# A change to a kernel

A Trainium2 kernel in raw Bass. Each change is traced through the code before it is run; then its result is given, and at the end why.

## The inputs

The reference program's inputs, by name, type and shape:

~~~text
L0_attn_x: float32 [4, 512, 128]
L0_attn_Wq: float32 [128, 128]
L0_attn_bq: float32 [128]
L0_attn_Wk: float32 [128, 128]
L0_attn_bk: float32 [128]
L0_attn_Wv: float32 [128, 128]
L0_attn_bv: float32 [128]
L0_attn_Wl: float32 [128, 128]
L0_attn_bl: float32 [128]
L0_attn_Wo: float32 [128, 128]
L0_attn_bo: float32 [128]
L0_ffn_W_r: float32 [128, 128]
L0_ffn_W_k: float32 [128, 128]
L0_ffn_W_v: float32 [128, 128]
L0_ffn_mu_r: float32 [128]
L0_ffn_mu_k: float32 [128]
~~~

## The kernel

This version passes the check below. Parts that the changes do not touch are left out, as marked.

~~~python
import concourse.bass as bass
from concourse import mybir
from contextlib import ExitStack
def sandwich_kernel(nc, x, Wq, bq, Wk, bk, Wv, bv, Wl, bl, Wo, bo, W_r, W_k, W_v, mu_r, mu_k, out):
    fp32 = mybir.dt.float32
    bf16 = mybir.dt.bfloat16
    u32 = mybir.dt.uint32
    ALU = mybir.AluOpType
    ACT = mybir.ActivationFunctionType
    AX = mybir.AxisListType
    ds = bass.ds
    NB, T, E = x.shape
    H = 16
    D = E // H
    P = 128
    NT = T // P
    GH = 4
    NG = H // GH
    BLK = NG * NT
    LEAD = 6
    PARTS = 3
    ROWS = PARTS * PARTS * D
    KEXP = ROWS + PARTS
    PAD = 64
    QUAD = 32
    SCALE = float(D) ** -0.5
    EPS = 1e-5
    MINUS_ONES = 0xBF80BF80
    ctx = ExitStack()
    with ctx:
        def sb(name, shape, dt=fp32):
            return ctx.enter_context(nc.sbuf_tensor(name, shape, dt))
        def pb(name, shape, dt=fp32):
            return ctx.enter_context(nc.psum_tensor(name, shape, dt))
# ... lines 35 to 41 stand in the diff
        WQ, WK, WV, WL, WO, WR, WKF, WVF = range(8)
        w_T = sb("w_T", [P, 5, E])
        T_WK, T_WV, T_WR, T_WKF, T_WVF = range(5)
        w_kl = sb("w_kl", [P, 2, E])
        vec = sb("vec", [P, 8])
        V_BQ, V_BK, V_BV, V_BL, V_MR, V_MK = range(6)
        b_kl = sb("b_kl", [P, 2])
        bvl_wide = sb("bvl_wide", [P, P])
        bo_row = sb("bo_row", [1, E])
        ones_row = sb("ones_row", [1, P])
        bout = sb("bout", [P, NT, E])
        neghalf = sb("neghalf", [P, NT])
        eps = sb("eps", [P, NT])
        one = sb("one", [P, 1])
# ... lines 56 to 58 left out
        warm = sb("warm", [P, T], bf16)
        x_all = sb("x_all", [P, NB, NT * E])
        st_x = sb("st_x", [P, NB, NT, 6])
        mv_x = sb("mv_x", [P, NB, NT, 2])
        ve_x = sb("ve_x", [P, NB, NT])
        rs_x = sb("rs_x", [P, NB, NT])
        xh = sb("xh", [P, NB, NT, E])
        xhT = sb("xhT", [P, 2, T])
        qf = sb("qf", [P, T])
        qr = sb("qr", [P, T])
        qp = sb("qp", [P, 2, PARTS, T], bf16)
        kf = sb("kf", [P, T])
        kr = sb("kr", [P, T])
        kp = sb("kp", [P, 2, PARTS, T], bf16)
        v_st = sb("v_st", [P, NB, NT * H * D])
        QS = [sb(f"QS{g}", [P, GH, T], bf16) for g in range(NG)]
        KS = [sb(f"KS{g}", [P, GH, T], bf16) for g in range(NG)]
        Vg = sb("Vg", [P, NG, NT, GH, QUAD])
# ... lines 77 to 79 left out
        mm = sb("mm", [P, P], bf16)
        mmT = sb("mmT", [PARTS * MC, P], bf16)
        pT = sb("pT", [P, 2, GH, T])
        o_sb = sb("o_sb", [P, T])
        rsum = sb("rsum", [P, NT, GH])
        oq = sb("oq", [P, NT, H, D])
# ... lines 86 to 101 left out
        x1h = sb("x1h", [P, NT, E])
        xs = sb("xs", [P, 1 + T])
        dx = sb("dx", [P, T])
        xr = sb("xr", [P, T])
        xk = sb("xk", [P, T])
        krelu = sb("krelu", [P, T])
        kact = sb("kact", [P, T])
        er = sb("er", [P, NT * E])
        rr = sb("rr", [P, NT * E])
        f_sb = sb("f_sb", [P, NT, E])
# ... lines 112 to 117 left out
        zf = sb("zf", [P, NT, E])
        out_sb = sb("out_sb", [P, NT, E])
        w_mix = sb("w_mix", [P, 5, E])
        w_cen = sb("w_cen", [P, 2, E])
        st_w = sb("st_w", [P, 2, 6])
        mv_w = sb("mv_w", [P, 2, 2])
        psA = pb("psA", [P, 2, 2, T])
        psB = pb("psB", [P, 2, T])
        psO = pb("psO", [P, T])
        psM = pb("psM", [P, T])
        psM_b = psM[:, :].bitcast(bf16)
        s_vec = sem("s_vec")
        s_w = [sem(f"s_w{i}") for i in range(8)]
        s_xin = [sem(f"s_xin{b}") for b in range(NB)]
# ... lines 132 to 134 left out
        s_pad = sem("s_pad")
        s_wt = sem("s_wt")
        s_wtc = sem("s_wtc")
        s_wkl = sem("s_wkl")
        s_wklc = sem("s_wklc")
        s_bkl = sem("s_bkl")
        s_bklc = sem("s_bklc")
        s_wide = sem("s_wide")
        s_bo = sem("s_bo")
        s_boc = sem("s_boc")
        x_st = sem("x_st")
# ... lines 146 to 151 stand in the diff
        q_tak = sem("q_tak")
        q_r1 = sem("q_r1")
        q_p1 = sem("q_p1")
        q_p2 = sem("q_p2")
        k_rdy = sem("k_rdy")
        k_tak = sem("k_tak")
        k_r1 = sem("k_r1")
        k_p1 = sem("k_p1")
        k_p2 = sem("k_p2")
        v_rdy = sem("v_rdy")
        v_tak = sem("v_tak")
        q_wr = [sem(f"q_wr{b}") for b in range(NB)]
        k_wr = [sem(f"k_wr{b}") for b in range(NB)]
        ld = [sem(f"ld{g}") for g in range(NG)]
        LW = 1 + PARTS
# ... lines 167 to 257 left out
        z_bank = {"on": (psA[:, 0, 0, :], psA[:, 0, 1, :]), "oT": (psA[:, 1, 0, :], psA[:, 1, 1, :]),
                  "y": (psB[:, 0, :], psB[:, 1, :]), "x1T": (psM[:, :], psO[:, :])}
        z_bank.update({"r": z_bank["on"], "kf": z_bank["oT"], "f": z_bank["y"]})
# ... lines 261 to 264 left out
        JOBS = [("F", "on-1", on_tak, NG, 0), ("M", "m1", m_tak, NG, 2), ("F", "oT", oT_tak, 1, 0),
                ("F", "y", y_tak, 1, 0), ("N", "on0", on_tak, NG, 1), ("M", "m2", m_tak, NG, 3),
                ("F", "x1T", x1T_tak, 1, 0), ("N", "on1", on_tak, NG, 2), ("M", "m3", m_tak, NG, 4),
                ("F", "r", r_tak, 1, 0), ("F", "kf", kf_tak, 1, 0), ("F", "f", f_tak, 1, 0),
                ("L", "m4", m_tak, NG, 5), ("N", "on2", on_tak, NG, 3)]
        PE_AT = {"on-1": (2, 1), "m1": (2, 4), "oT": (3, 0), "y": (3, 3), "on0": (5, 1), "m2": (6, 2),
                 "x1T": (8, 4), "on1": (9, 1), "m3": (10, 3), "r": (10, 4), "kf": (11, 3),
                 "f": (13, 0), "m4": (14, 3), "on2": (15, 0)}
        ACT_AT = {"o-1": (1, 1), "m1": (3, 0), "oT": (3, 1), "o0": (5, 0), "m2": (7, 0), "x1T": (9, 0),
                  "o1": (9, 0), "m3": (10, 1), "r": (11, 0), "kf": (12, 0), "o2": (13, 0),
# ... lines 275 to 280 left out
        def job_before(b, job, first, last):
# ... lines 282 to 285 left out
            _, _, taken, a, c = have[at - 1]
            return taken, b * a + c
# ... lines 288 to 290 left out
        def score_bank(n, i, last):
            if last and n >= TAIL and i >= 2:
                return psA[:, 0, i - 2, :]
            return psB[:, i % 2, :]
        block = ctx.enter_context(nc.Block())
        @block.sync
        def _(sp):
            def load_x(b):
# ... lines 299 to 317 stand in the diff
                    write_k(b, i)
            def load_q(b, g):
                src = q_scr[ds(b, 1), :, :, GH * g:GH * (g + 1), :]
                sp.dma_start(QS[g][0:ROWS, :, :].rearrange("p h n -> p (h n)"),
                             src.rearrange("a i d h n -> (a i d) (h n)").unsqueeze(1)
                             .broadcast_to([PARTS * D, PARTS, GH * T])).then_inc(ld[g], 16)
            def load_k(b, g):
                src = k_scr[ds(b, 1), :, :, GH * g:GH * (g + 1), :]
# ... lines 326 to 332 stand in the diff
                             mmT[:, :]).then_inc(m_in, 16)
            def store(b):
# ... lines 335 to 356 stand in the diff
            for b in range(1, NB):
                sp.wait_ge(q_wr[b], 16 * PARTS)
                sp.wait_ge(k_wr[b], 16 * PARTS)
            def batch(b, first, last):
                for g in range(NG):
                    if g < NG - 1 or not last:
                        put_maxima(b * NG + (g + 1), (g + 1) % NG)
                    if not last:
                        sp.wait_ge(b_rdy, b * (BLK * GH) + GH * NT * (g + 1))
                        load_q(b + 1, g)
                        load_k(b + 1, g)
# ... lines 368 to 370 left out
            with sp.Fori(1, NB - 1) as i:
                batch(i, False, False)
            batch(NB - 1, False, True)
            for u in range(2):
                sp.wait_ge(z_out, u + 1)
                sp.dma_start(out[NB - 1, z_cols(u), :].rearrange("(t p) c -> p t c", p=P),
                             out_sb[:, HALF * u:HALF * (u + 1), :]).then_inc(z_wr, 16)
            sp.wait_ge(out_wr, 16 * (NB - 1))
            sp.wait_ge(z_wr, 16 * 2)
        @block.gpsimd
        def _(pool):
            steps = [0]
            def link(ins):
                steps[0] += 1
                ins.then_inc(s_const, 1)
                pool.wait_ge(s_const, steps[0])
            link(nc.gpsimd.memset(ident[:, :], 0.0))
            link(nc.gpsimd.affine_select(out=ident[:, :], in_=ident[:, :], compare_op=ALU.not_equal,
# ... lines 389 to 392 left out
            link(last)
            def copy(dst, src, free):
                return nc.gpsimd.tensor_tensor(dst, src, one[:, :].broadcast_to([P, free]), ALU.mult)
            def rstd_x(b):
                pool.wait_ge(x_st, (b + 1) * (2 * NT))
                nc.gpsimd.tensor_tensor(ve_x[:, b, :], mv_x[:, b, :, 1], eps[:, :],
                                        ALU.add).then_inc(x_ve, 1)
                pool.wait_ge(x_ve, b + 1)
                nc.gpsimd.tensor_tensor(rs_x[:, b, :], ve_x[:, b, :], neghalf[:, :],
                                        ALU.pow).then_inc(x_rs, 1)
            def scale_and_shift(b, stats, mv, ve, rs, nm, nb, v_sem, r_sem, m_sem, b_sem):
                pool.wait_ge(stats, (b + 1) * (2 * NT))
                nc.gpsimd.tensor_tensor(ve[:, :], mv[:, :, 1], eps[:, :], ALU.add).then_inc(v_sem, 1)
                nc.gpsimd.tensor_tensor(nm[:, :], mv[:, :, 0], minus[:, :], ALU.mult).then_inc(m_sem, 1)
# ... lines 407 to 410 left out
                nc.gpsimd.tensor_tensor(nb[:, :], nm[:, :], rs[:, :], ALU.mult).then_inc(b_sem, 1)
            def split_qk(b):
                for full, rest, parts, taken, r1, p2 in ((qf, qr, qp, q_tak, q_r1, q_p2),
                                                         (kf, kr, kp, k_tak, k_r1, k_p2)):
                    pool.wait_ge(taken, b * 2 + 2)
                    pool.wait_ge(p2, b)
                    nc.gpsimd.tensor_tensor(rest[:, :], full[:, :], parts[:, b % 2, 0, :],
                                            ALU.subtract).then_inc(r1, 1)
                for rest, parts, p1, p2 in ((qr, qp, q_p1, q_p2), (kr, kp, k_p1, k_p2)):
                    pool.wait_ge(p1, b + 1)
                    nc.gpsimd.tensor_tensor(parts[:, b % 2, 2, :], rest[:, :], parts[:, b % 2, 1, :],
                                            ALU.subtract).then_inc(p2, 1)
            def v_group(b, g, first):
                if not first:
                    pool.wait_ge(pv_done, b * BLK + (NT * (g + 1) - BLK))
                v = v_st[:, ds(b, 1), :].rearrange("p a (t h d) -> p (a t) h d", t=NT, h=H)
                nc.gpsimd.tensor_tensor(Vg[:, g, :, :, 0:D], v[:, :, GH * g:GH * (g + 1), :],
                                        one[:, :].unsqueeze(2).unsqueeze(3).broadcast_to([P, NT, GH, D]),
                                        ALU.mult).then_inc(vg_rdy, 1)
            def split_maxima(n, g):
# ... lines 431 to 434 left out
                copy(mm[:, 0:MC], m, MC).then_inc(m_p0, 1)
                pool.wait_ge(m_p0, n + 1)
                nc.gpsimd.tensor_tensor(r, m, mm[:, 0:MC], ALU.subtract).then_inc(m_r1, 1)
                pool.wait_ge(m_r1, n + 1)
                copy(mm[:, MC:2 * MC], r, MC).then_inc(m_p1, 1)
                pool.wait_ge(m_p1, n + 1)
                nc.gpsimd.tensor_tensor(mm[:, 2 * MC:3 * MC], r, mm[:, MC:2 * MC],
                                        ALU.subtract).then_inc(m_p2, 1)
            def pad(g):
# ... lines 444 to 463 stand in the diff
            split_qk(2)
            split_maxima(0, 0)
            split_qk(3)
            def batch(b, first, last):
                if not first:
                    v_group(b, NG - 1, False)
                split_maxima(b * NG + 1, 1)
# ... lines 471 to 494 left out
            def normalise_rows(e, src, dst, rs, nb, shifts, done, before):
# ... lines 496 to 498 left out
                nc.gpsimd.tensor_tensor(idle_p[:, :], one[:, :], one[:, :], ALU.mult)
                for t in range(NT):
                    last = nc.gpsimd.tensor_scalar(dst[:, t, :], src[:, t, :], rs[:, t:t + 1],
                                                   nb[:, t:t + 1], ALU.mult, ALU.add)
                last.then_inc(done, 1)
            def add_x(e):
                pool.wait_ge(y_z, e + 1)
                nc.gpsimd.tensor_tensor(x1[:, :, :].rearrange("p t c -> p (t c)"),
                                        x_all[:, ds(e, 1), :].rearrange("p a n -> p (a n)"),
                                        zy[:, :, :].rearrange("p t c -> p (t c)"),
                                        ALU.add).then_inc(x1_rdy, 1)
            def subtract_previous(e):
                pool.wait_ge(x1T_tak, e + 1)
                nc.gpsimd.tensor_tensor(dx[:, :], xs[:, 1:1 + T], xs[:, 0:T],
                                        ALU.subtract).then_inc(d_rdy, 1)
            def add_one(e):
                pool.wait_ge(r_tak, e + 1)
                nc.gpsimd.tensor_tensor(rr[:, :], er[:, :], one[:, :].broadcast_to([P, NT * E]),
                                        ALU.add).then_inc(r_add, 1)
            def square(e):
                pool.wait_ge(kf_tak, e + 1)
                nc.gpsimd.tensor_tensor(kact[:, :], krelu[:, :], krelu[:, :],
                                        ALU.mult).then_inc(ka_rdy, 1)
            def finish(e):
# ... lines 523 to 527 left out
                nc.gpsimd.tensor_tensor(out_sb[:, :, :], x1[:, :, :], zf[:, :, :],
                                        ALU.add).then_inc(out_rdy, 1)
            batch(0, True, False)
            with pool.Fori(1, NB - 1) as i:
                batch(i, False, False)
            batch(NB - 1, False, True)
            def z_rstd(u, stats, mv, ve, rs, v_sem, r_sem):
                h = slice(HALF * u, HALF * (u + 1))
                pool.wait_ge(stats, 2 * HALF * (u + 1))
                nc.gpsimd.tensor_tensor(ve[:, h], mv[:, h, 1], eps[:, h], ALU.add).then_inc(v_sem, 1)
# ... lines 538 to 542 left out
                z_rstd(u, z_1st, mv_1, ve_1, rs_1, z_1ve, z_1rs)
            for u in range(2):
                pool.wait_ge(z_relu, u + 1)
                nc.gpsimd.tensor_tensor(kact[:, z_cols(u)], krelu[:, z_cols(u)], krelu[:, z_cols(u)],
                                        ALU.mult).then_inc(z_ka, 1)
            for u in range(2):
                z_rstd(u, z_fst, mv_f, ve_f, rs_f, z_fve, z_frs)
        @block.scalar
# ... lines 551 to 560 stand in the diff
                    act.wait_ge(v_rdy, b - 1)
                nc.scalar.copy(xhT[:, b % 2, :], psB[:, 0, :]).then_inc(xT_tak, 1)
            def take_parts(b, ps, full, parts, bias, ready, r1, taken, written):
                act.wait_ge(ready, b + 1)
                if b >= 1:
                    act.wait_ge(r1, b)
                if b >= 2:
                    act.wait_ge(written[b - 2], 16 * PARTS)
                nc.scalar.activation(full[:, :], ps[:, :], ACT.Identity, bias=bias).then_inc(taken, 1)
                nc.scalar.activation(parts[:, b % 2, 0, :], ps[:, :], ACT.Identity,
                                     bias=bias).then_inc(taken, 1)
            def take_q(b):
                take_parts(b, psO, qf, qp, vec[:, V_BQ:V_BQ + 1], q_rdy, q_r1, q_tak, q_wr)
            def take_k(b):
                take_parts(b, psM, kf, kp, b_kl[:, 0:1], k_rdy, k_r1, k_tak, k_wr)
            def second_part(b, rest, parts, r1, p1):
                act.wait_ge(r1, b + 1)
                nc.scalar.copy(parts[:, b % 2, 1, :], rest[:, :]).then_inc(p1, 1)
# ... lines 579 to 598 stand in the diff
            last.then_inc(s_boc, 1)
            def take_first_maxima(_):
                take_maxima(0, psB[:, 0, :].bitcast(bf16))
            def second_q(b):
# ... lines 603 to 613 stand in the diff
                if later(n):
                    act.wait_ge(on_rdy, n)
                nc.scalar.copy(o_sb[:, :], psO[:, :]).then_inc(o_tak, 1)
            def take_oT(e):
                act.wait_ge(oT_rdy, e + 1)
                nc.scalar.copy(oT[:, :], psM[:, :]).then_inc(oT_tak, 1)
            def take_x1T(e):
                act.wait_ge(x1T_rdy, e + 1)
                nc.scalar.copy(xs[:, 1:1 + T], psM[:, :]).then_inc(x1T_tak, 1)
            def take_kf(e):
                act.wait_ge(kf_rdy, e + 1)
                nc.scalar.activation(krelu[:, :], psM[:, :], ACT.Relu).then_inc(kf_tak, 1)
            def take_r(e):
                act.wait_ge(r_rdy, e + 1)
                nc.scalar.activation(er[:, :], psM[:, :], ACT.Exp, scale=-1.0).then_inc(r_tak, 1)
            def exponentials(b, n, i, last):
# ... lines 630 to 632 left out
                nc.scalar.activation(pT[:, n % 2, i, :], score_bank(n, i, last), ACT.Exp,
                                     scale=SCALE).then_inc(e_rdy, 1)
# ... lines 635 to 664 left out
            for u in range(2):
                act.wait_ge(z_oT, u + 1)
                nc.scalar.copy(oT[:, z_cols(u)], z_bank["oT"][u][:, z_cols(u)]).then_inc(z_oTc, 1)
# ... lines 668 to 671 left out
            def z_take_r(u):
                act.wait_ge(z_r, u + 1)
                nc.scalar.activation(er[:, z_cols(u)], z_bank["r"][u][:, z_cols(u)], ACT.Exp,
                                     scale=-1.0).then_inc(z_er, 1)
            def z_add_one(u):
                act.wait_ge(z_er, u + 1)
                nc.scalar.activation(rr[:, z_cols(u)], er[:, z_cols(u)], ACT.Identity,
                                     bias=one[:, :]).then_inc(z_add, 1)
            def z_take_k(u):
                act.wait_ge(z_kf, u + 1)
                nc.scalar.activation(krelu[:, z_cols(u)], z_bank["kf"][u][:, z_cols(u)],
# ... lines 683 to 691 left out
            for u in range(2):
                act.wait_ge(z_fst, 2 * HALF * (u + 1))
                for t in z_tiles(u):
                    last = nc.scalar.activation(zf[:, t, :], f_sb[:, t, :], ACT.Identity, scale=-1.0,
                                                bias=mv_f[:, t, 0:1])
                last.then_inc(z_fc, 1)
        @block.vector
        def _(dve):
            def tile_stats(src, st, s, tiles):
                for t in tiles:
                    nc.vector.bn_stats(st[:, t, :], src(t)).then_inc(s[0], 1)
            def stats(src, st, mv, s, left=range(NT)):
                tile_stats(src, st, s, left)
# ... lines 705 to 708 left out
            def x_stats(b):
                dve.wait_ge(s_xin[b], 16)
                stats(lambda t: x_all[:, b, E * t:E * (t + 1)], st_x[:, b, :, :], mv_x[:, b, :, :], (x_st, b))
            def x_normalise(b):
                dve.wait_ge(x_rs, b + 1)
                for t in range(NT):
                    last = nc.vector.tensor_scalar(xh[:, b, t, :], x_all[:, b, E * t:E * (t + 1)],
# ... lines 716 to 749 stand in the diff
                    dve.wait_ge(m_p2, group - 1)
                c = NT * h + 2 * u
                nc.vector.tensor_reduce(out=mx[:, g % 2, c:c + 2], in_=psA[:, u, :, :],
                                        axis=AX.X, op=ALU.max).then_inc(a_max, 1)
            def normalise(n, g, oq_read):
                dve.wait_ge(on_rdy, n + 1)
                o = psM[:, :].rearrange("p (t h c) -> p t h c", t=NT, h=GH)
                nc.vector.reciprocal(rsum[:, :, :], o[:, :, :, D]).then_inc(o_rec, 1)
                dve.wait_ge(o_rec, n + 1)
                if oq_read is not None:
                    dve.wait_ge(oT_rdy, oq_read)
                nc.vector.tensor_tensor(oq[:, :, GH * g:GH * (g + 1), :], o[:, :, :, 0:D],
                                        rsum[:, :, :].unsqueeze(3).broadcast_to([P, NT, GH, D]),
                                        ALU.mult).then_inc(on_tak, 1)
# ... lines 764 to 769 stand in the diff
                                        bout[:, :, :].rearrange("p t c -> p (t c)"),
                                        ALU.add).then_inc(y_tak, 1)
                dve.wait_ge(y_tak, e + 1)
            def y_stats(e, first):
                src, to = (lambda t: ysb[:, t, :]), (y_st, e)
                if first:
                    tile_stats(src, st_y, to, range(HALF))
                else:
                    stats(src, st_y, mv_y, to, range(HALF, NT))
            def x1_stats(e, first):
                src, to = (lambda t: x1[:, t, :]), (x1_st, e)
                if first:
                    dve.wait_ge(x1_rdy, e + 1)
                    tile_stats(src, st_1, to, range(HALF))
                else:
                    stats(src, st_1, mv_1, to, range(HALF, NT))
            def mix(e, dst, mu, s):
                dve.wait_ge(d_rdy, e + 1)
                nc.vector.scalar_tensor_tensor(out=dst[:, :], in0=dx[:, :], scalar=vec[:, mu:mu + 1],
                                               in1=xs[:, 0:T], op0=ALU.mult, op1=ALU.add).then_inc(s, 1)
            def take_f(e):
                dve.wait_ge(f_rdy, e + 1)
                dve.wait_ge(r_rec, (e + 1) * NT)
                nc.vector.tensor_tensor(f_sb[:, :, :].rearrange("p t c -> p (t c)"), psM[:, :],
                                        er[:, :], ALU.mult).then_inc(f_tak, 1)
                dve.wait_ge(f_tak, e + 1)
            def f_stats(e, first):
                src, to = (lambda t: f_sb[:, t, :]), (f_st, e)
                if first:
                    tile_stats(src, st_f, to, range(HALF))
                else:
                    stats(src, st_f, mv_f, to, range(HALF, NT))
            def sigmoid_part(e, t):
                dve.wait_ge(r_add, e + 1)
                nc.vector.reciprocal(er[:, E * t:E * (t + 1)], rr[:, E * t:E * (t + 1)])\
# ... lines 805 to 816 left out
            def last_weights():
                for i, (mu, w) in enumerate(((V_MR, T_WR), (V_MK, T_WKF))):
                    nc.vector.tensor_scalar(w_mix[:, 2 * i, :], w_T[:, w, :], vec[:, mu:mu + 1], None,
                                            ALU.mult).then_inc(z_w, 1)
                nc.vector.tensor_scalar(w_mix[:, 4, :], w_T[:, T_WVF, :], -1.0, None,
                                        ALU.mult).then_inc(z_w, 1)
# ... lines 823 to 826 left out
                for i, w in enumerate((T_WR, T_WKF)):
                    nc.vector.tensor_tensor(w_mix[:, 2 * i + 1, :], w_T[:, w, :], w_mix[:, 2 * i, :],
                                            ALU.subtract).then_inc(z_w, 1)
# ... lines 830 to 833 left out
                for i in range(2):
                    nc.vector.tensor_scalar(w_cen[:, i, :], rows[i], mv_w[:, i, 0:1], None,
                                            ALU.subtract).then_inc(z_c, 1)
# ... lines 837 to 868 left out
            def z_normalise(u):
# ... lines 870 to 872 left out
                nc.vector.reciprocal(rsum[:, h, :], o[:, :, :, D]).then_inc(z_rec, 1)
                dve.wait_ge(z_rec, u + 1)
                nc.vector.tensor_tensor(oq[:, h, GH * (NG - 1):H, :], o[:, :, :, 0:D],
                                        rsum[:, h, :].unsqueeze(3).broadcast_to([P, HALF, GH, D]),
                                        ALU.mult).then_inc(z_oq, 1)
            def z_stats(u, src, st, mv, s):
                for t in z_tiles(u):
                    nc.vector.bn_stats(st[:, t, :], src(t)).then_inc(s, 1)
# ... lines 881 to 888 left out
            def z_scale_add(u, src, rs, other, dst, scales, done):
                dve.wait_ge(scales, u + 1)
                for t in z_tiles(u):
                    last = nc.vector.scalar_tensor_tensor(out=dst[:, t, :], in0=src(t),
                                                          scalar=rs[:, t:t + 1], in1=other(t),
                                                          op0=ALU.mult, op1=ALU.add)
                last.then_inc(done, 1)
            def z_take_x1(u):
                z_scale_add(u, z_y(u), rs_y, lambda t: x_all[:, e, E * t:E * (t + 1)], x1, z_yrs, z_x1)
# ... lines 898 to 902 left out
            def z_normalise_x1(u):
                dve.wait_ge(z_1rs, u + 1)
                for t in z_tiles(u):
                    last = nc.vector.tensor_scalar(x1h[:, t, :], x1[:, t, :], mv_1[:, t, 0:1],
                                                   rs_1[:, t:t + 1], ALU.subtract, ALU.mult)
# ... lines 908 to 911 left out
            def z_take_f(u):
# ... lines 913 to 915 left out
                nc.vector.tensor_tensor(f_sb[:, h, :].rearrange("p t c -> p (t c)"),
                                        z_bank["f"][u][:, z_cols(u)], er[:, z_cols(u)],
                                        ALU.mult).then_inc(z_f, 1)
                dve.wait_ge(z_f, u + 1)
                z_stats(u, lambda t: f_sb[:, t, :], st_f, mv_f, z_fst)
            dve.wait_ge(pv_done, NB * BLK)
            for u in range(2):
                nc.vector.tensor_copy(o_sb[:, z_cols(u)], psO[:, z_cols(u)]).then_inc(z_o, 1)
            z_normalise(0)
            z_normalise(1)
            for step in (z_take_y, z_take_x1, z_normalise_x1, z_take_gate):
                step(0)
                step(1)
            z_take_f(0)
            z_take_f(1)
            dve.wait_ge(out_wr, 16 * (NB - 1))
            z_write(0)
# ... lines 933 to 947 stand in the diff
                    last = nc.tensor.matmul(psM[:, E * t:E * (t + 1)], lhs[:, P * t:P * (t + 1)], rhs,
                                            start=True, stop=True)
                last.then_inc(ready, 1)
            def transposes(src, ready):
                for t in range(NT):
# ... lines 953 to 971 stand in the diff
                if e:
                    pe.wait_ge(v_tak, e)
                for t in range(NT):
                    last = nc.tensor.matmul(psB[:, 1, E * t:E * (t + 1)], xhT[:, e % 2, P * t:P * (t + 1)],
                                            w_kl[:, 1, :], start=True, stop=True)
                last.then_inc(v_rdy, 1)
            def job_m(n, bank=psM_b):
                pe.wait_ge(m_p2, n + 1)
                nc.tensor.transpose(bank[:, 0:P], mm[:, :], ident_b[:, :]).then_inc(m_rdy, 1)
# ... lines 981 to 986 left out
            def job_y(e):
                pe.wait_ge(oT_tak, e + 1)
                product_by_tile(oT, w_in[:, WO, :], y_rdy)
# ... lines 990 to 992 left out
            def job_kf(e):
                pe.wait_ge(xk_rdy, e + 1)
                nc.tensor.matmul(psM[:, :], w_T[:, T_WKF, :], xk[:, :], start=True, stop=True)\
                    .then_inc(kf_rdy, 1)
            def job_r(e):
                pe.wait_ge(xr_rdy, e + 1)
                product_by_tile(xr, w_T[:, T_WR, :], r_rdy)
            def job_f(e):
                pe.wait_ge(ka_rdy, e + 1)
                product_by_tile(kact, w_T[:, T_WVF, :], f_rdy)
            def scores_for_maxima(e, a, g, h, u, j, free=False):
                if u == 0 and j == 0 and h == 0:
                    pe.wait_ge(ld[g], (e + 1) * (16 * LW))
# ... lines 1006 to 1008 left out
                score = nc.tensor.matmul(psA[:, u, j, :], QS[g][0:ROWS, h, P * t:P * (t + 1)],
# ... lines 1010 to 1012 left out
            def scores_for_exponentials(b, n, i, later_tile, last):
# ... lines 1014 to 1016 left out
                if last and n >= TAIL and i >= 2 and n == TAIL:
                    if i == 2:
                        pe.wait_ge(a_max, 2 * BLK * NB)
# ... lines 1020 to 1025 left out
            def times_v(b, n, later_group):
                g, t = n // NT % NG, n % NT
                if t == 0:
                    pe.wait_ge(vg_rdy, b * NG + (n // NT + 1))
                    if later_group:
                        pe.wait_ge(o_tak, b * NG + n // NT)
                pe.wait_ge(e_rdy, b * (BLK * GH) + GH * (n + 1))
                for i in range(GH):
# ... lines 1034 to 1064 stand in the diff
                         (2, 1): (("xT", 3),),
                         (4, 0): (("q", 3), ("k", 3),),
                         (5, 0): (("v", 3),)}
            for a in range(LEAD):
                for u in range(2):
                    if a == 0 and u == 1:
                        pe.wait_ge(s_boc, 1)
                    if a == GH and u == 1:
                        pe.wait_ge(xT_tak, NB)
                        job_m(0, psB[:, 0, :].bitcast(bf16))
                    for j in range(2):
                        scores_for_maxima(0, a, a // GH, a % GH, u, j, a == 0)
                    for job, e in LEAD_JOBS.get((a, u), ()):
                        {"xT": job_xT, "q": job_q, "k": job_k, "v": job_v}[job](e)
            pe.wait_ge(v_tak, NB)
            pe.wait_ge(m_tak, 1)
            def batch(b, first, last):
                def jobs(n, place):
                    for kind, name, _, _, _ in JOBS:
                        if PE_AT[name] == (n, place) and not (first and kind == "F") \
                                and not (last and kind == "L"):
                            pe.wait_ge(*job_before(b, name, first, last))
                            run_job(name)
                def run_job(name):
# ... lines 1089 to 1092 left out
                    else:
                        {"oT": job_oT, "y": job_y, "x1T": job_x1T, "r": job_r, "kf": job_kf,
                         "f": job_f}[name](b - 1)
                for n in range(BLK):
# ... lines 1097 to 1114 left out
                    if first and n == 0:
                        pe.wait_ge(k_tak, 2 * NB)
                        pe.wait_ge(q_tak, 2 * NB)
# ... lines 1118 to 1132 left out
            def z_transposes(u, bank, src, ready):
                for t in z_tiles(u):
                    last = nc.tensor.transpose(z_bank[bank][u][:, P * t:P * (t + 1)], src(t), ident[:, :])
                last.then_inc(ready, 1)
            def z_product_by_tile(u, bank, *terms, ready):
# ... lines 1138 to 1141 left out
                last.then_inc(ready, 1)
# ... lines 1143 to 1174 left out
                    last = nc.tensor.matmul(z_bank["kf"][u][:, z_cols(u)], w_mix[:, 2 + i, :],
                                            xs[:, c:c + HALF * P], start=(i == 0), stop=(i == 1))
# ... lines 1177 to 1184 left out
            for u in range(2):
                pe.wait_ge(z_ka, u + 1)
                z_product_by_tile(u, "f", (lambda t: kact[:, P * t:P * (t + 1)], w_mix[:, 4, :]),
                                  ready=z_fp)
_INS = ["x", "Wq", "bq", "Wk", "bk", "Wv", "bv", "Wl", "bl", "Wo", "bo"]
_FFN = ["W_r", "W_k", "W_v", "mu_r", "mu_k"]
def kernel(**inputs):
# ... lines 1192 to 1197 left out
    for name in ["L0_attn_" + n for n in _INS] + ["L0_ffn_" + n for n in _FFN]:
        a = _np.ascontiguousarray(inputs[name])
        arrays[f"in_{name}_dram"] = a
        args.append(nc.dram_tensor(f"in_{name}_dram", a.shape, _mybir.dt.from_np(a.dtype),
                                   kind="ExternalInput").ap())
# ... lines 1203 to 1207 left out
~~~

## The check

Each version is built for the chip and then run in the instruction-level simulator with its race detector on. The run must end, and the outputs must be finite and agree with the reference within bounds. A version can fail by a data race, a semaphore race, a deadlock, NaN or inf, wrong values, a read of memory that it has not written, or a refusal by the build. The simulator fills memory that was never written with NaN and refuses most reads of bytes that still belong to an earlier tile.

## Change 1, to the kernel above

~~~diff
--- before.py
+++ after.py
@@ -35,7 +35,7 @@
         def sem(name):
             return ctx.enter_context(nc.semaphore(name))
         q_scr = nc.dram_tensor("q_scr", [NB, PARTS, D, H, T], bf16, kind="Internal").ap()
-        k_scr = nc.dram_tensor("k_scr", [NB, PARTS, D, H, T], bf16, kind="Internal").ap()
+        k_scr = nc.dram_tensor("k_scr", [NB, D, PARTS, H, T], bf16, kind="Internal").ap()
         ident = sb("ident", [P, P])
         ident_b = sb("ident_b", [P, P], bf16)
         w_in = sb("w_in", [P, 9, E])
@@ -146,6 +146,9 @@
         x_ve = sem("x_ve")
         x_rs = sem("x_rs")
         x_h = sem("x_h")
+        x_c = sem("x_c")
+        x_h0 = sem("x_h0")
+        x_ha = sem("x_ha")
         xT_rdy = sem("xT_rdy")
         xT_tak = sem("xT_tak")
         q_rdy = sem("q_rdy")
@@ -299,19 +302,20 @@
                 sp.dma_start(x_all[:, b, :].rearrange("p (t c) -> p t c", t=NT),
                              x[b, :, :].rearrange("(t p) c -> p t c", p=P)).then_inc(s_xin[b], 16)
             load_x(0)
-            for i, w in ((WQ, Wq), (WK, Wk), (WV, Wv), (WL, Wl)):
+            for i, w in ((WK, Wk), (WV, Wv), (WL, Wl), (WQ, Wq)):
                 sp.dma_start(w_in[:, i, :], w[:, :]).then_inc(s_w[i], 16)
+            load_x(1)
             for i, v in ((V_BQ, bq), (V_BK, bk), (V_BV, bv), (V_BL, bl), (V_MR, mu_r), (V_MK, mu_k)):
                 sp.dma_start(vec[:, i:i + 1], v.rearrange("(p a) -> p a", a=1)).then_inc(s_vec, 16)
             sp.dma_start(bo_row[:, :], bo.rearrange("(a n) -> a n", a=1)).then_inc(s_vec, 16)
             def write_part(b, i, scr, parts, made, written):
                 sp.wait_ge(made, 2 * b + 2 if i == 0 else b + 1)
-                sp.dma_start(scr[b, i, :, :, :].rearrange("d h n -> h d n"),
-                             parts[:, b % 2, i, :]).then_inc(written[b], 16)
+                sp.dma_start(scr.rearrange("d h n -> h d n"), parts[:, b % 2, i, :])\
+                    .then_inc(written[b], 16)
             def write_q(b, i):
-                write_part(b, i, q_scr, qp, (q_tak, q_p1, q_p2)[i], q_wr)
+                write_part(b, i, q_scr[b, i, :, :, :], qp, (q_tak, q_p1, q_p2)[i], q_wr)
             def write_k(b, i):
-                write_part(b, i, k_scr, kp, (k_tak, k_p1, k_p2)[i], k_wr)
+                write_part(b, i, k_scr[b, :, i, :, :], kp, (k_tak, k_p1, k_p2)[i], k_wr)
             def write_parts(b):
                 for i in range(PARTS):
                     write_q(b, i)
@@ -326,7 +330,7 @@
                 for i in range(PARTS):
                     r = PARTS * D * i
                     sp.dma_start(KS[g][r:r + PARTS * D, :, :].rearrange("p h n -> p (h n)"),
-                                 src.rearrange("a j d h n -> (a d) j (h n)")).then_inc(ld[g], 16)
+                                 src.rearrange("a d j h n -> (a d j) (h n)")).then_inc(ld[g], 16)
             def put_maxima(n, g):
                 sp.wait_ge(m_tak, n + 1)
                 sp.dma_start(QS[g][ROWS:KEXP, :, :].rearrange("p h n -> p (h n)"),
@@ -335,22 +339,26 @@
                 sp.wait_ge(out_rdy, b + 1)
                 sp.dma_start(out[ds(b, 1), :, :].rearrange("a (t p) c -> (a p) t c", p=P),
                              out_sb[:, :, :]).then_inc(out_wr, 16)
-            for b in range(1, NB):
+            for b in range(2, NB):
                 load_x(b)
-            write_q(0, 0)
-            write_k(0, 0)
-            write_q(0, 1)
-            write_q(0, 2)
-            write_k(0, 1)
-            write_k(0, 2)
+            for i in range(PARTS):
+                write_k(0, i)
+                write_q(0, i)
+            sp.wait_ge(s_pad, NG)
+            sp.wait_ge(k_wr[0], 16 * PARTS)
+            load_k(0, 0)
             sp.wait_ge(q_wr[0], 16 * PARTS)
-            for g in range(NG):
-                sp.wait_ge(s_pad, NG)
+            load_q(0, 0)
+            write_q(1, 0)
+            write_k(1, 0)
+            load_k(0, 1)
+            load_q(0, 1)
+            for i in range(1, PARTS):
+                write_q(1, i)
+                write_k(1, i)
+            for g in range(2, NG):
+                load_k(0, g)
                 load_q(0, g)
-                if g == 0:
-                    sp.wait_ge(k_wr[0], 16 * PARTS)
-                load_k(0, g)
-            write_parts(1)
             put_maxima(0, 0)
             for b in range(2, NB):
                 write_parts(b)
@@ -444,20 +452,20 @@
                 nc.gpsimd.memset(KS[g][PAD:KEXP, :, :].rearrange("p h n -> p (h n)").bitcast(u32),
                                  MINUS_ONES).then_inc(s_pad, 1)
                 pool.wait_ge(s_pad, g + 1)
-            pad(0)
+            link(nc.gpsimd.memset(Vg[:, :, :, :, :].rearrange("p g t h c -> p (g t h c)"), 0.0))
             rstd_x(0)
-            link(nc.gpsimd.memset(mm[:, :], 0.0))
+            pool.wait_ge(x_rs, 1)
+            for g in range(NG):
+                pad(g)
             link(nc.gpsimd.memset(ones_row[:, :], 1.0))
-            for g in range(1, NG):
-                pad(g)
             rstd_x(1)
             pool.wait_ge(x_rs, 2)
-            link(nc.gpsimd.memset(Vg[:, :, :, :, :].rearrange("p g t h c -> p (g t h c)"), 0.0))
+            link(nc.gpsimd.memset(mm[:, :], 0.0))
             link(nc.gpsimd.memset(Vg[:, :, :, :, D:D + 1], 1.0))
             link(nc.gpsimd.memset(xs[:, 0:1], 0.0))
-            for b in range(2, NB):
-                rstd_x(b)
+            rstd_x(2)
             split_qk(1)
+            rstd_x(3)
             pool.wait_ge(v_tak, 1)
             for g in range(NG):
                 v_group(0, g, True)
@@ -551,10 +559,19 @@
         def _(act):
             for i, w in ((WO, Wo), (WR, W_r), (WKF, W_k), (WVF, W_v)):
                 act.dma_start(w_in[:, i, :], w[:, :]).then_inc(s_w[i], 16)
-            act.wait_ge(s_wt, 5)
-            nc.scalar.copy(w_T[:, 0:4, :].rearrange("p a n -> p (a n)"), psA[:, 0, 0, :])\
+            act.wait_ge(s_wt, 2)
+            nc.scalar.copy(w_T[:, 0:2, :].rearrange("p a n -> p (a n)"), psA[:, 0, 0, 0:2 * E])\
                 .then_inc(s_wtc, 1)
-            nc.scalar.copy(w_T[:, 4, :], psA[:, 0, 1, 0:E]).then_inc(s_wtc, 1)
+            def scale_x(t):
+                act.wait_ge(x_c, t // 2 + 1)
+                act.wait_ge(x_rs, 1)
+                nc.scalar.activation(xh[:, 0, t, :], xh[:, 0, t, :], ACT.Identity,
+                                     scale=rs_x[:, 0, t:t + 1]).then_inc(x_ha, 1)
+            scale_x(1)
+            scale_x(3)
+            act.wait_ge(s_wkl, 2)
+            nc.scalar.copy(w_kl[:, :, :].rearrange("p a n -> p (a n)"), psA[:, 1, 0, 0:2 * E])\
+                .then_inc(s_wklc, 1)
             def take_xT(b):
                 act.wait_ge(xT_rdy, b + 1)
                 if b >= 2:
@@ -579,20 +596,27 @@
             def take_v(b):
                 act.wait_ge(v_rdy, b + 1)
                 nc.scalar.copy(v_st[:, b, :], psB[:, 1, :]).then_inc(v_tak, 1)
+            def take_first_part(ps, parts, bias, ready, taken):
+                act.wait_ge(ready, 1)
+                nc.scalar.activation(parts[:, 0, 0, :], ps[:, :], ACT.Identity,
+                                     bias=bias).then_inc(taken, 2)
             take_xT(0)
-            act.wait_ge(s_wkl, 2)
-            nc.scalar.copy(w_kl[:, :, :].rearrange("p a n -> p (a n)"), psA[:, 1, 0, 0:2 * E])\
-                .then_inc(s_wklc, 1)
-            act.wait_ge(s_vec, 16 * 7)
-            take_q(0)
             act.wait_ge(s_bklc, 2)
-            take_k(0)
+            take_first_part(psM, kp, b_kl[:, 0:1], k_rdy, k_tak)
+            take_first_part(psO, qp, vec[:, V_BQ:V_BQ + 1], q_rdy, q_tak)
+            second_part(0, kr, kp, k_r1, k_p1)
+            second_part(0, qr, qp, q_r1, q_p1)
             take_v(0)
+            act.wait_ge(s_wt, 5)
+            nc.scalar.copy(w_T[:, 2:4, :].rearrange("p a n -> p (a n)"), psA[:, 0, 1, 0:2 * E])\
+                .then_inc(s_wtc, 1)
+            nc.scalar.copy(w_T[:, 4, :], psA[:, 0, 1, 2 * E:3 * E]).then_inc(s_wtc, 1)
             def take_maxima(n, bank=psM_b):
                 act.wait_ge(m_rdy, n + 1)
                 if later(n):
                     act.wait_ge(m_in, n * 16)
                 nc.scalar.copy(mmT[:, :], bank[0:PARTS * MC, 0:P]).then_inc(m_tak, 1)
+            take_xT(1)
             act.wait_ge(s_bo, 1)
             for t in range(NT):
                 last = nc.scalar.copy(bout[:, t, :], psA[:, 1, 1, 0:E])
@@ -603,11 +627,10 @@
                 second_part(b, qr, qp, q_r1, q_p1)
             def second_k(b):
                 second_part(b, kr, kp, k_r1, k_p1)
-            for take, b in ((take_xT, 1), (take_q, 1), (take_k, 1), (second_q, 1), (take_xT, 2),
-                            (second_k, 1), (take_v, 1), (take_q, 2), (take_k, 2), (second_q, 2),
-                            (take_xT, 3), (second_k, 2), (take_v, 2), (take_q, 3),
-                            (take_first_maxima, 0), (take_k, 3), (take_v, 3), (second_q, 3),
-                            (second_k, 3)):
+            for take, b in ((take_q, 1), (take_k, 1), (take_v, 1), (second_q, 1), (take_xT, 2),
+                            (second_k, 1), (take_q, 2), (take_k, 2), (take_v, 2), (second_q, 2),
+                            (take_xT, 3), (second_k, 2), (take_first_maxima, 0), (take_q, 3),
+                            (take_k, 3), (take_v, 3), (second_q, 3), (second_k, 3)):
                 take(b)
             def take_o(n):
                 act.wait_ge(pv_done, (n + 1) * NT)
@@ -716,34 +739,43 @@
                                                    mv_x[:, b, t, 0:1], rs_x[:, b, t:t + 1],
                                                    ALU.subtract, ALU.mult)
                 last.then_inc(x_h, 1)
-            def split_first(full, rest, parts, taken, r1, p1, p2):
+            def first_rest(ps, bias, rest, parts, taken, r1):
                 dve.wait_ge(taken, 2)
-                nc.vector.tensor_tensor(rest[:, :], full[:, :], parts[:, 0, 0, :],
-                                        ALU.subtract).then_inc(r1, 1)
-                dve.wait_ge(r1, 1)
-                nc.vector.tensor_copy(parts[:, 0, 1, :], rest[:, :]).then_inc(p1, 1)
+                nc.vector.scalar_tensor_tensor(out=rest[:, :], in0=ps[:, :], scalar=bias,
+                                               in1=parts[:, 0, 0, :], op0=ALU.add,
+                                               op1=ALU.subtract).then_inc(r1, 1)
+            def third_part(rest, parts, p1, p2):
                 dve.wait_ge(p1, 1)
                 nc.vector.tensor_tensor(parts[:, 0, 2, :], rest[:, :], parts[:, 0, 1, :],
                                         ALU.subtract).then_inc(p2, 1)
             nc.vector.memset(warm[:, :], 0.0).then_inc(s_warm, 1)
             x_stats(0)
-            x_normalise(0)
+            dve.wait_ge(x_st, 2 * NT)
+            for t in (1, 3):
+                nc.vector.tensor_scalar(xh[:, 0, t, :], x_all[:, 0, E * t:E * (t + 1)],
+                                        mv_x[:, 0, t, 0:1], None, ALU.subtract).then_inc(x_c, 1)
+            dve.wait_ge(x_rs, 1)
+            for t in (0, 2):
+                nc.vector.tensor_scalar(xh[:, 0, t, :], x_all[:, 0, E * t:E * (t + 1)],
+                                        mv_x[:, 0, t, 0:1], rs_x[:, 0, t:t + 1],
+                                        ALU.subtract, ALU.mult).then_inc(x_h0, 1)
+            x_stats(1)
             dve.wait_ge(s_vec, 16 * 7)
             dve.wait_ge(s_bkl, 2)
             nc.vector.tensor_tensor(b_kl[:, 0:1], psA[:, 1, 1, 0:1], vec[:, V_BL:V_BL + 1],
                                     ALU.add).then_inc(s_bklc, 1)
             nc.vector.tensor_tensor(b_kl[:, 1:2], psA[:, 1, 1, 1:2], vec[:, V_BL:V_BL + 1],
                                     ALU.add).then_inc(s_bklc, 1)
-            x_stats(1)
-            split_first(qf, qr, qp, q_tak, q_r1, q_p1, q_p2)
             dve.wait_ge(s_bklc, 2)
+            first_rest(psM, b_kl[:, 0:1], kr, kp, k_tak, k_r1)
+            first_rest(psO, vec[:, V_BQ:V_BQ + 1], qr, qp, q_tak, q_r1)
+            third_part(kr, kp, k_p1, k_p2)
+            third_part(qr, qp, q_p1, q_p2)
+            x_normalise(1)
             nc.vector.tensor_copy(bvl_wide[:, :], b_kl[:, 1:2].broadcast_to([P, P])).then_inc(s_wide, 1)
-            split_first(kf, kr, kp, k_tak, k_r1, k_p1, k_p2)
-            x_normalise(1)
             x_stats(2)
             x_stats(3)
             x_normalise(2)
-            x_normalise(3)
             def maxima(group, a, g, h, u, free):
                 dve.wait_ge(a_rdy, a * 2 + (u + 1))
                 if h == 0 and u == 0 and free:
@@ -764,6 +796,8 @@
             for a in range(LEAD):
                 for u in range(2):
                     maxima(a // GH, a, a // GH, a % GH, u, False)
+                if a == 1:
+                    x_normalise(3)
             def take_y(e):
                 dve.wait_ge(y_rdy, e + 1)
                 nc.vector.tensor_tensor(ysb[:, :, :].rearrange("p t c -> p (t c)"), psM[:, :],
@@ -933,15 +967,16 @@
             z_write(1)
         @block.tensor
         def _(pe):
-            def keep_warm(count):
+            def keep_warm(count, bank=psA[:, 1, 0, :]):
                 for _ in range(count):
-                    nc.tensor.matmul(psA[:, 1, 0, :], warm[:, 0:P], warm[:, :], start=True, stop=True)
+                    nc.tensor.matmul(bank, warm[:, 0:P], warm[:, :], start=True, stop=True)
             pe.wait_ge(s_warm, 1)
             keep_warm(9)
             pe.wait_ge(s_ident, 1)
             for j, i in ((T_WK, WK), (T_WV, WV), (T_WR, WR), (T_WKF, WKF), (T_WVF, WVF)):
                 pe.wait_ge(s_w[i], 16)
-                nc.tensor.transpose(psA[:, 0, j // 4, E * (j % 4):E * (j % 4 + 1)], w_in[:, i, :],
+                bank, c = (0, j) if j < 2 else (1, j - 2)
+                nc.tensor.transpose(psA[:, 0, bank, E * c:E * (c + 1)], w_in[:, i, :],
                                     ident[:, :]).then_inc(s_wt, 1)
             def product_by_tile(lhs, rhs, ready):
                 for t in range(NT):
@@ -953,19 +988,27 @@
                     last = nc.tensor.transpose(psM[:, P * t:P * (t + 1)], src(t), ident[:, :])
                 last.then_inc(ready, 1)
             def job_xT(e):
-                pe.wait_ge(x_h, e + 1)
+                if e:
+                    pe.wait_ge(x_h, e)
                 for t in range(NT):
+                    if e == 0:
+                        pe.wait_ge((x_h0, x_ha)[t % 2], t // 2 + 1)
                     last = nc.tensor.transpose(psB[:, 0, P * t:P * (t + 1)], xh[:, e, t, :], ident[:, :])
                 last.then_inc(xT_rdy, 1)
             def job_q(e):
                 pe.wait_ge(xT_tak, e + 1)
                 if e:
                     pe.wait_ge(q_tak, 2 * e)
+                if e == 1:
+                    pe.wait_ge(q_r1, 1)
                 nc.tensor.matmul(psO[:, :], w_in[:, WQ, :], xhT[:, e % 2, :], start=True, stop=True)\
                     .then_inc(q_rdy, 1)
             def job_k(e):
+                pe.wait_ge(xT_tak, e + 1)
                 if e:
                     pe.wait_ge(k_tak, 2 * e)
+                if e == 1:
+                    pe.wait_ge(k_r1, 1)
                 nc.tensor.matmul(psM[:, :], w_kl[:, 0, :], xhT[:, e % 2, :], start=True, stop=True)\
                     .then_inc(k_rdy, 1)
             def job_v(e):
@@ -1034,31 +1077,36 @@
                     last = nc.tensor.matmul(psO[QUAD * i:QUAD * (i + 1), :], Vg[:, g, t, i, :],
                                             pT[:, n % 2, i, :], start=(t == 0), stop=(t == NT - 1))
                 last.then_inc(pv_done, 1)
-            job_xT(0)
-            pe.wait_ge(s_wtc, 2)
+            pe.wait_ge(s_wtc, 1)
             pe.wait_ge(s_w[WL], 16)
             for j in range(2):
                 nc.tensor.matmul(psA[:, 1, 0, E * j:E * (j + 1)], w_T[:, T_WK + j, :], w_in[:, WL, :],
                                  start=True, stop=True).then_inc(s_wkl, 1)
-            job_q(0)
+            keep_warm(4, psB[:, 1, :])
+            job_xT(0)
             pe.wait_ge(s_vec, 16 * 7)
             for j in range(2):
                 nc.tensor.matmul(psA[:, 1, 1, j:j + 1], w_in[:, WL, :], vec[:, V_BK + j:V_BK + j + 1],
                                  start=True, stop=True).then_inc(s_bkl, 1)
             pe.wait_ge(s_wklc, 1)
             job_k(0)
+            pe.wait_ge(s_w[WQ], 16)
+            job_q(0)
             job_v(0)
+            keep_warm(12)
+            job_xT(1)
             pe.wait_ge(s_wide, 1)
             pe.wait_ge(s_w[WO], 16)
             pe.wait_ge(s_const, 5)
             nc.tensor.matmul(psA[:, 1, 1, 0:E], bvl_wide[:, :], w_in[:, WO, :], start=True, stop=False)
             nc.tensor.matmul(psA[:, 1, 1, 0:E], ones_row[:, :], bo_row[:, :], start=False,
                              stop=True).then_inc(s_bo, 1)
-            keep_warm(8)
-            job_xT(1)
             job_q(1)
             job_k(1)
-            LEAD_JOBS = {(0, 0): (("xT", 2), ("v", 1),),
+            job_v(1)
+            keep_warm(4)
+            pe.wait_ge(s_wtc, 3)
+            LEAD_JOBS = {(0, 0): (("xT", 2),),
                          (1, 0): (("q", 2),),
                          (1, 1): (("k", 2),),
                          (2, 0): (("v", 2),),
~~~

### Trace

1. Hunks in order.
 - `k_scr` becomes `[NB, D, PARTS, H, T]`.
 - New semaphores `x_c`, `x_h0`, `x_ha`.
 - SP: WQ is loaded last, `load_x(1)` comes earlier, `write_part` takes a sliced scratch, `load_k` uses `(a d j)`, and the writes and loads of batches 0 and 1 are interleaved.
 - Pool: the Vg memset is first, all pads follow `rstd_x(0)`, mm is later, and `rstd_x(3)` comes after `split_qk(1)`.
 - ACT: `w_T` copies are split (s_wtc now reaches 3), `scale_x`, `take_first_part` with an increment of 2, and a new take order.
 - DVE: `first_rest`/`third_part`, four-way normalise of batch 0, `x_normalise(3)` inside the lead loop.
 - PE: transposes go to psA[0,0] and psA[0,1]; warm-up on psB[1]; new waits in `job_xT`, `job_q`, `job_k`; `job_v(1)` is earlier.

2. Scratch layout. `write_k` passes `k_scr[b, :, i, :, :]`, shape [8,16,512], rearranged to h d n, against 128 rows of kp. `load_k` takes `[1,8,3,4,512]` to `(a d j) (h n)`: 24 rows of 2048, row 3d+j. The d step is 3·H·T and the j step H·T, so they merge. QS row 24i+3d+j holds q_i[d] by the broadcast over 3; KS row 24i+3d+j holds k_j[d]. All nine products still pair. The head slice is still dim 3.

3. DRAM order. `load_k(0, 0)` follows `sp.wait_ge(k_wr[0], 16 * PARTS)`, and `load_q(0, 0)` follows the wait of 48 on `q_wr[0]`. Loads for g=1..3 are issued later by the same sequencer. Each ld[g] gets 3+1 DMAs = 64 = 16·LW. KS rows 64..71 are memset by `pad`, then overwritten; `sp.wait_ge(s_pad, NG)` precedes all loads.

4. Is WQ landed when `job_q(0)` reads it, now that it is issued after WL? `pe.wait_ge(s_w[WQ], 16)` stands directly before it. The skill's DMA page says that queue order gives no completion order; this wait does not rely on it.

5. Pool chain. PE waits `s_const` 5 before reading ones_row. Formerly mm and ones_row were the two links after the constants; now Vg and ones_row are. The value at ones_row is unchanged, and so is the total: six links before, six after, counting mm, Vg, the D column, xs and ones_row alike. Vg zero comes before the D-column ones, each link waited on. Lines 389 to 392 are left out, but the position does not depend on them.

6. Batch 0 normalise. DVE waits x_st 8, writes t=1 (x_c=1) and t=3 (x_c=2). ACT `scale_x(1)` waits x_c≥1, `scale_x(3)` waits x_c≥2, both x_rs≥1, in place on the same bytes, raising x_ha to 1 and 2. DVE writes t=0,2 after x_rs≥1, raising x_h0. PE waits x_h0≥1, x_ha≥1, x_h0≥2, x_ha≥2 for t=0..3. The value (x−mean)·rstd is complete on all four. Each semaphore has one incrementer. For e≥1, x_h counts only batches 1..3, so `x_h >= e` matches.

7. w_T copies. j=0,1 go to psA[0,0] columns 0..255; j=2,3,4 to psA[0,1] columns 0..383. ACT waits s_wt≥2 and reads bank [0,0] while PE may write bank [0,1]: different banks. Later, after s_wt≥5, it copies 0:2E to w_T[2:4] and 2E:3E to w_T[4]. Does PE overwrite [0,1] with scores first? `pe.wait_ge(s_wtc, 3)` precedes the lead loop. The first wkl product needs only T_WK and T_WV: s_wtc≥1 suffices.

8. Warm-up banks. `keep_warm(4, psB[:, 1, :])` runs while ACT may copy psA[1,0] to w_kl; psB[1] has no reader yet. `keep_warm(12)` writes psA[1,0] after `s_wklc` 1. The bo matmul overwrites psA[1,1], which DVE read for b_kl; s_wide comes after DVE's wait on s_bklc 2. The final `keep_warm(4)` again uses psA[1,0], untouched by bout's reads in [1,1].

9. First split. ACT reads psM, raises k_tak by 2, then psO, q_tak by 2. DVE reads psM only after k_tak≥2 and psO after q_tak≥2, so ACT and DVE are never on one bank together. Both operands are legal: psM/psO is the one PSUM input, parts is in SBUF. rest = (ps+bias)−part0, as formerly. Bias: b_kl is waited through s_bklc; vec reaches ACT through DVE's `s_vec` 112 wait before raising s_bklc. Overwrite by batch 1: `job_q(1)` waits q_tak 2 and q_r1 1; `job_k(1)` k_tak 2 and k_r1 1.

10. Is an increment of 2 on a compute instruction legal? The Trainium skill's overview lists compute semaphores as incrementing by 1, with DMA by 16. Nothing printed shows the builder refusing a 2, so a small H risk remains. For values, the waits are at 2 (SP, DVE, PE), and batch 1 goes to 4, so no wait falls between.

11. Mixed incrementers. q_r1: DVE to 1, Pool to 2. Pool's `split_qk(1)` first waits `p2 >= 1`, which follows r1=1 through ACT's p1. p1 is all ACT. p2: DVE 1, Pool 2, after Pool's own wait on 1. That also protects qr from overwrite while DVE or ACT reads it. `take_q(2)` reuses slot 0 after q_wr[0] 48.

12. xhT reuse: slot 0 by `take_xT(2)` needs v_rdy≥1 and `job_v(0)` is the last reader; slot 1 by `take_xT(3)` needs v_rdy≥2, `job_v(1)`. psB[0] for xT(1) is free because `job_k(0)` waited xT_tak 1; xT(2) after `job_q(1)` waited 2; xT(3) after q(2) waited 3. `job_v(1)` waits v_tak 1.

13. Deadlock at `x_normalise(3)` after a=1? It needs x_rs 4: Pool `rstd_x(3)` after `split_qk(1)`, which needs q_p1, k_p1 ≥2. ACT `second_k(1)` follows `take_xT(2)`; PE issues xT(2) at (0,0), needing ld[0] (SP issued it before waiting on batch 1) and x_h≥2 (before the lead loop on DVE). `rstd_x(2)` needs `x_stats(2)`, also earlier. It closes. s_boc: ACT does take_xT(1) and then bout; PE does xT(1) and then bo.

14. `take_first_maxima` before `take_q(3)`: PE issues q(3), k(3) at (4,0), then `job_m(0)` at (4,1). q(3) needs q_tak 6, from `take_q(2)`, earlier on ACT. m_p2 1 needs Pool past `split_qk(2)`, which needs `second_q(2)` and `second_k(2)`, both ahead of the maxima on ACT. `take_xT(3)` needs only `x_normalise(3)`, whose chain lies before Pool's `split_qk(2)`. v(3) at (5,0) needs v_tak 3, from `take_v(2)`. No cycle. SP's `put_maxima(0, 0)` waits only for m_tak 1; `take_q(3)` needs q_wr[1], issued ahead of it.

15. Weighing. No printed path leaves a race, a cycle or a wrong index. The riskiest new access is DVE's read of psO/psM beside ACT and the next PE write; `pe.wait_ge(q_r1, 1)` and `pe.wait_ge(k_r1, 1)` close it. Residual risk is the increment of 2 and the left-out lines. The forecast is a pass.

Verdict before the run: it passes the check (chance of passing: 84 in 100).

### Result

The version passed the check. It also gave the right result on a Trainium2 chip.

## Why change 1 passed

A near version failed with a data race:

~~~text
RaceCondition: Serialization hazard (Pool instruction with Q7 core 4 writing SBUF partitions 64-79 then Pool instruction with Q7 core 0 writing SBUF partitions 64-79): the earlier instruction is Pool instruction #15 and engine Pool is only synchronized with Pool instructions through #14 when the current instruction issues; two Q7 cores both reading, or both writing, the same 16 SBUF partitions at the same time can corrupt data and hang the Pool engine (seen on trn2 hardware). Make the Pool engine wait for the earlier instruction's completion before it issues the current one.
Earlier instruction:
[cut]
~~~

From that version to this one:

~~~diff
--- before.py
+++ after.py
@@ -455,4 +455,5 @@
             link(nc.gpsimd.memset(Vg[:, :, :, :, :].rearrange("p g t h c -> p (g t h c)"), 0.0))
             rstd_x(0)
+            pool.wait_ge(x_rs, 1)
             for g in range(NG):
                 pad(g)
~~~

The place that could most easily break is the move of the pads on Pool. The second op of `rstd_x(0)` writes `rs_x[:, b, :]` from partition 0, so core 4 writes partitions 64-79. `pad` writes `KS[g][PAD:KEXP, :, :]` from partition 64, so core 0 writes those same partitions. Only `pool.wait_ge(x_rs, 1)` between them makes the power op complete first.

The near version lacks that one line. Its message reports core 4, then core 0, writing partitions 64-79, with Pool synchronised only through #14 while the earlier instruction is #15. The cut message names neither. The one added line waits on `x_rs`, which the power op raises, and the race is gone with it, so the earlier instruction is the power op. The later one has core 0 on partitions 64-79, so it starts at partition 64, as the memset in `pad` does.

The Trainium skill's GPSIMD page agrees that consecutive Pool instructions are no barrier between cores.

In the earlier kernel `pad(0)` stood ahead of `rstd_x(0)` and ended in its own wait. The later pads followed `link(nc.gpsimd.memset(mm[:, :], 0.0))`. That memset starts at partition 0, and each core reaches it after its share of the power op, so its wait covered both.

The trace in hindsight. The forecast was right. Steps 6 to 14 closed the cross-engine waits, but none tested the Pool core map. Step 1 omits the added `pool.wait_ge(x_rs, 1)`, and step 5 checks only `s_const` and the order of the Vg writes.

Step 5 is false in "six links before, six after": the writes it names (mm, Vg, the D column, xs, ones_row) are five links in each version.

Step 14 is false in "`take_xT(3)` needs only `x_normalise(3)`": `act.wait_ge(v_rdy, b - 1)` also asks for `v_rdy` 2, met by `job_v(1)`.

The result settles step 10: the increment of 2 builds, and the chip run gave the right result. Step 6 takes it that `x_st` 8 covers the writes of `mv_x`; the lines that make those writes are left out, and only the run bears this out.

To carry over. When Pool instructions are reordered so that one starting at partition 64 follows one starting at partition 0, map the cores from each operand's start partition and look for a Pool wait on the earlier one's completion wherever different cores touch the same 16 partitions.
